# A change to a kernel

A Trainium2 kernel in raw Bass. Each change is traced through the code before it is run; then its result is given, and at the end why.

## The inputs

From the reference program:

~~~python
kernel_name = 'mk_seq_postln_d2_jaxref_r8_1ee4e5'
~~~

The reference program's inputs, by name, type and shape:

~~~text
L0_attn_x: float32 [4, 1024, 128]
L0_attn_W0: float32 [256, 128]
L0_attn_b0: float32 [256]
L0_attn_W1: float32 [256, 128]
L0_attn_b1: float32 [256]
L0_ffn_wg: float32 [8, 128]
L0_ffn_w1: float32 [8, 256, 128]
L0_ffn_w3: float32 [8, 256, 128]
L0_ffn_w2: float32 [8, 128, 256]
L1_attn_Wq: float32 [128, 512]
L1_attn_Wk: float32 [128, 64]
L1_attn_Wv: float32 [128, 64]
L1_attn_Wo: float32 [256, 128]
L1_ffn_gate_w: float32 [8, 128]
L1_ffn_gate_b: float32 [8]
L1_ffn_w1: float32 [8, 128, 256]
L1_ffn_b1: float32 [8, 256]
L1_ffn_w2: float32 [8, 256, 128]
L1_ffn_b2: float32 [8, 128]
~~~

## The kernel

This version passes the check below. Parts that the changes do not touch are left out, as marked.

~~~python
from contextlib import ExitStack
import numpy as np
import concourse.bass as bass
from concourse import mybir
F32 = mybir.dt.float32
F32R = mybir.dt.float32r
ALU = mybir.AluOpType
ACT = mybir.ActivationFunctionType
AX = mybir.AxisListType
P = 128
BATCH = 4
SEQ = 1024
CH = 512
NC = SEQ // CH
NT = SEQ // P
TPC = CH // P
E = 8
HALF = 2
UNITS = NC * E * HALF
LAG = 4
NU, NB, NX = 4, 6, 8
NP = 3
QT = 2
NQ = NT // QT
PAIRS = 5
HEADS, KV, HD = 8, 2, 32
G = HEADS // KV
ROT = HD // 4
RH = ROT // 2
NH = HEADS + KV
QKV = HEADS * HD + 2 * KV * HD
MU = G * TPC * NC
EPS = 1e-5
SCALE = float(HD) ** -0.5
def max_unit(m):
    gc, u = divmod(m, MU)
    g, qc = divmod(gc, NC)
    c, jt = divmod(u, G * TPC)
    return g, jt // TPC, qc * TPC + jt % TPC, c
def summed(k):
    return k // NT * (NT - 1) + k % NT
def unit(n):
    c, eh = divmod(n, E * HALF)
    return c, eh, slice(c * CH, (c + 1) * CH)
def woven(main, side, start, every):
    out, side = [], list(side)
    for n, step in enumerate(main):
        out.append(step)
        if n >= start and (n - start) % every == 0 and side:
            out.append(side.pop(0))
    return out + side
def recurrence_steps():
    out = []
    for k in range(2 * NC):
        out += [("gate", k), ("hidden", k), ("state", k)]
    return out + [("next_x",)] + norm_steps(0) + route_steps(0)
def norm_steps(i):
    out = []
    for c in range(NC):
        out += [("norm_turn", i, c), ("norm_apply", i, c)] + [("norm_back", i, c)] * (i < 3)
    return out
def route_steps(i):
    return [("logits", i), ("choose", i)] + [("weights", i, c) for c in range(NC)]
def first_expert_steps():
    return [("mix0", n) for n in range(UNITS + LAG)]
def second_expert_steps():
    return [("mix1", n) for n in range(UNITS + LAG)]
def project_steps():
    return norm_steps(1) + [("qkv", t) for t in range(NT)] + [("ogate", k) for k in range(KV * NC)]
def head_steps():
    turns = [[("turn_heads", q, n) for n in range(PAIRS)] for q in range(NQ)]
    maxima = [("max", m) for m in range(MU)]
    out = [("stack", 0), ("stack", 1)] + turns[0] + [("stack", 2)] + turns[1] + [("stack", 3)]
    return out + woven(turns[2] + turns[3], maxima[:MU // 2], 0, 1) + maxima[MU // 2:] + [("row", 0)]
def attention_steps():
    out, m = [], MU
    for k in range(KV * NC * NT):
        gc, t = divmod(k, NT)
        for q in range(4):
            if q % 2 == 0:
                out.append(("scores", k, q // 2))
            elif k >= 1 and q == 1:
                out.append(("values", k - 1))
            elif k >= 1:
                out.append(("sum", k - 1))
            for _ in range((2, 1, 2, 1)[q]):
                if gc < KV * NC - 1 and m < MU * (gc + 2):
                    out.append(("max", m))
                    m += 1
        if gc < KV * NC - 1 and t == NT - 2:
            out.append(("row", gc + 1))
        if gc >= 1 and t < 4:
            out.append((("take_out", "denominators", "invert", "gated")[t], gc - 1))
    last = KV * NC - 1
    return out + [("values", KV * NC * NT - 1), ("sum", KV * NC * NT - 1), ("take_out", last)]
def join_steps():
    last = KV * NC - 1
    return [("denominators", last), ("invert", last), ("gated", last)] + [("project_out", c) for c in range(NC)] \
        + norm_steps(2) + route_steps(1)
def last_norm_steps():
    return norm_steps(3) + [("store", c) for c in range(NC)]
def build_network(nc, d, out):
    ctx = ExitStack()
    place = [nc.sbuf_base]
    def sb(name, shape, dt=F32, at=None):
        size = int(np.prod(shape[1:])) * 4
        if at is None:
            place[0] = (place[0] + 31) // 32 * 32
            at, place[0] = place[0], place[0] + size
        t = nc.alloc_sbuf_tensor_at(name, shape, dt, offset=at)
        where[name] = at
        ends.append(at + size)
        return t
    with ctx:
        where, ends = {}, []
        def sem(name):
            return ctx.enter_context(nc.semaphore(name))
        ps = ctx.enter_context(nc.psum_tensor("ps", [P, 8, CH], F32))
# ... lines 119 to 130 left out
        ogate_w = sb("ogate_w", [P, HEADS * HD])
        out_w = sb("out_w", [P, KV, P])
        cos = sb("cos", [P, NT, RH])
        sin = sb("sin", [P, NT, RH])
# ... lines 135 to 155 left out
        wT = [sb(f"wT{i}", [2 * E, SEQ], F32R) for i in range(2)]
        mpart = sb("mpart", [P, KV, G, NT, NC])
        mneg = sb("mneg", [P, KV * NC, G * TPC])
        mrow = sb("mrow", [G * TPC, KV * NC, P], F32R)
        h_last = sb("h_last", [P, 1])
        gT = sb("gT", [P, KV, SEQ])
        rden = sb("rden", [P, TPC, G])
        dsum = sb("dsum", [P, CH])
        val = sb("val", [P, NT, KV * HD])
        qk = sb("qk", [P, NT, NH * HD])
        g_a = sb("g_a", [P, CH], at=where["qk"])
        g_z = sb("g_z", [P, CH], at=where["qk"] + 4 * CH)
        g_s = sb("g_s", [P, CH], at=where["qk"] + 8 * CH)
        hid = sb("hid", [P, SEQ], at=where["qk"] + 12 * CH)
        kT = sb("kT", [3 * HD + 1, KV, SEQ], F32R)
        region = where["kT"]
        qT = sb("qT", [3 * HD + 1, KV * NC, G, CH], F32R)
        stack = sb("stack", [P, 2, QT, NH, 3 * HD], F32R)
        rope = [sb(f"rope{i}", [P, QT, NH, RH]) for i in range(4)]
        prob = [sb(f"prob{n}", [P, G, CH], at=at)
                for n, at in enumerate((where["stack"], where["stack"] + 4 * G * CH, where["xh2"]))]
        psum = [sb(f"psum{n}", [P, 2, CH], at=where[at]) for n, at in enumerate(("xT2", "wT1"))]
        raw = sb("raw", [P, 5, E * 2 * P], at=region)
        e_t = sb("e_t", [P, CH], at=region)
        e_u = sb("e_u", [P, NU, CH], at=region + 4 * CH)
        e_h = sb("e_h", [P, NB, CH], at=region + 4 * CH * (1 + NU))
        e_hh = sb("e_hh", [P, NX, CH], F32R, at=region + 4 * CH * (1 + NU + NB))
        e_hl = sb("e_hl", [P, NX, CH], F32R, at=region + 4 * CH * (1 + NU + NB + NX))
        assert max(ends) <= nc.sbuf_usable_end, (max(ends), nc.sbuf_usable_end)
        RNN, MAXB, OB, SB0 = 4, 0, 2, 5
        DB = (3,) * (KV * NC - 1) + (6,)
        NORM_TURN = {0: 4, 1: 7, 2: 7, 3: 7}
        NORM_BACK = {0: 4, 1: 3, 2: 7}
        ROUTE = {0: 4, 1: 7}
        SPREAD, DOWN, OUTB = 4, 6, 7
        PROJ = (3, 7)
        HEADB = 2
        const_made, vec_const = sem("const_made"), sem("vec_const")
        small_in, raw_in = sem("small_in"), [sem(f"raw_in{n}") for n in range(5)]
        names = [f"norm{i}_{x}" for i in range(4) for x in ("in", "turned", "var", "rstd", "done", "back")]
        names += [f"{x}{i}_made" for i in range(3) for x in ("xh", "xT", "xl")]
        names += [f"route{i}_{x}" for i in range(2) for x in ("mm", "logit", "exp", "weight", "turned", "wT")]
        names += [f"mix{i}_{x}" for i in range(2) for x in ("mm", "act", "h", "hi", "lo", "down")]
        names += """gate_mm gate_made hidden_mm hidden_made gru_state gru_sum vec_step
            hi_made lo_made
            qkv_mm qkv_read rope_done stack_act stack_vec heads_turned headT_made
            ogate_mm ogate_done max_mm max_red max_neg mrow_turned mrow_made mrow_placed
            score_mm prob_made pv_mm pv_read pair_summed third_summed fourth_summed den_mm den_read den_turned rden_made
            rden_mm att_made wo_mm out_stored next_in ones_row""".split()
        s = {n: sem(n) for n in names}
        turn_sems = range(s[names[0]].num, s[names[-1]].num + 1)
        assert len(turn_sems) == len(names)
        raws = [("up0", up_w[0]), ("gate_up", gate_up_w), ("down0", down_w[0]),
                ("up1", up_w[1]), ("down1", down_w[1])]
        PAIR_ORDER = (PAIRS - 1,) + tuple(range(PAIRS - 1))
        def headT(pair, q):
            if pair < G * KV // 2:
                g, j = divmod(2 * pair, G)
                c, half = divmod(q, 2)
                return qT[0:3 * HD, g * NC + c, j:j + 2, half * QT * P:(half + 1) * QT * P]
            return kT[0:3 * HD, :, q * QT * P:(q + 1) * QT * P]
        def turn(steps, b=None, nxt=None):
            held = set(x for st in steps for x in (st[0], st[:2]))
            attention, experts0, experts1 = "scores" in held, "mix0" in held, "mix1" in held
            def ordinal(gc):
                return gc - 1 if gc else (KV * NC - 1 if attention else 0)
            def max_ordinal(m):
                return ordinal(m // MU) * MU + m % MU
            with nc.Block() as block:
                @block.tensor
                def _(pe):
                    def mm3(to, w, k, xhi, xlo, start=True, stop=True):
                        cols = slice(k * P, (k + 1) * P)
                        pe.matmul(to, w[:, 0, cols], xhi, start=start, stop=False)
                        pe.matmul(to, w[:, 1, cols], xhi, start=False, stop=False)
                        return pe.matmul(to, w[:, 0, cols], xlo, start=False, stop=stop)
                    def gate(k):
                        layer, c = divmod(k, NC)
                        if k == 0 and not attention:
                            pe.wait_ge(small_in, SMALL)
                            pe.wait_ge(const_made, 4)
                            pe.wait_ge(vec_const, 3)
                        if k >= 1:
                            pe.wait_ge(s["gru_state"], k)
                        x = (x_seq if layer == 0 else hid)[:, c * CH:(c + 1) * CH]
                        pe.matmul(ps[:, RNN], gru_w[:, layer, 0:P], x, start=True, stop=True)\
                          .then_inc(s["gate_mm"], 1)
                    def hidden(k):
                        layer, c = divmod(k, NC)
                        pe.wait_ge(s["gate_made"], k + 1)
                        x = (x_seq if layer == 0 else hid)[:, c * CH:(c + 1) * CH]
                        pe.matmul(ps[:, RNN], gru_w[:, layer, P:2 * P], x, start=True, stop=True)\
                          .then_inc(s["hidden_mm"], 1)
                    def norm_turn(i, c):
                        pe.wait_ge(s[f"norm{i}_in"], NC if i in (0, 2) else c + 1)
                        if c >= 1:
                            pe.wait_ge(s[f"norm{i}_done"], c)
                            if i in (0, 2):
                                pe.wait_ge(s[f"xT{i}_made"], c)
                        elif i == 1 and experts1:
                            pe.wait_ge(s["route1_wT"], NC)
                        elif i == 3 and "ogate" in held:
                            pe.wait_ge(s["ogate_done"], KV * NC)
                        for t in range(TPC):
                            tok = (c * TPC + t) * P
# ... lines 261 to 263 left out
                    def norm_back(i, c):
                        pe.wait_ge(s[f"norm{i}_done"], c + 1)
                        if c >= 1:
                            pe.wait_ge(s[f"xT{i}_made"], c)
                        for t in range(TPC):
                            mm = pe.transpose(ps[:, NORM_BACK[i], t * P:(t + 1) * P],
                                              x_tok[:, c * TPC + t], ident[:])
                        mm.then_inc(s[f"norm{i}_back"], 1)
                    def logits(i):
                        x = xT[2 * i]
                        pe.wait_ge(s[f"xT{2 * i}_made"], NC)
                        for t in range(NT):
                            mm = pe.matmul(ps[:, ROUTE[i], t * E:(t + 1) * E], x[:, t * P:(t + 1) * P],
                                           route_w[:, i], start=True, stop=True)
                        mm.then_inc(s[f"route{i}_mm"], 1)
                    def weights(i, c):
                        pe.wait_ge(s[f"route{i}_weight"], 1)
                        if c >= 1:
                            pe.wait_ge(s[f"route{i}_wT"], c)
                        for t in range(TPC):
                            mm = pe.transpose(ps[0:2 * E, ROUTE[i], t * P:(t + 1) * P],
                                              wstack[:, c * TPC + t].bitcast(F32), ident[:])
                        mm.then_inc(s[f"route{i}_turned"], 1)
                    def spread(i, n):
                        c, eh, tok = unit(n)
                        m = n // HALF
                        if m >= 2:
                            pe.wait_ge(s[f"mix{i}_h"], 2 * (m - 1))
                        pe.matmul(ps[:, SPREAD + m % 2], pick[:, eh // HALF:eh // HALF + 1].broadcast_to([2 * E, P]),
                                  wT[i][:, tok], start=True, stop=True)
                    def down(i, n):
                        c, eh, tok = unit(n)
                        if eh == 0 and c >= 1:
                            pe.wait_ge(s[f"norm{1 + 2 * i}_in"], c)
                        if n == 0 and i == 0 and attention:
                            pe.wait_ge(s["att_made"], KV * NC)
                        if eh == 0 and i == 1:
                            if c == 0 and experts0:
                                pe.wait_ge(s["norm1_in"], NC)
                            pe.matmul(ps[:, DOWN], down_b[:], wT[1][:, tok].bitcast(F32), start=True, stop=False)
                        pe.wait_ge(s[f"mix{i}_hi"], n + 1)
                        pe.wait_ge(s[f"mix{i}_lo"], n + 1)
                        mm3(ps[:, DOWN], down_w[i], eh, e_hh[:, n % NX], e_hl[:, n % NX],
                            start=i == 0 and eh == 0, stop=eh == E * HALF - 1).then_inc(s[f"mix{i}_down"], 1)
                    def mix0(n):
                        if n == 0:
                            pe.wait_ge(s["route0_wT"], NC)
                            pe.wait_ge(s["xl0_made"], NC)
                            if not attention:
                                pe.wait_ge(s["lo_made"], len(raws))
                        if n == 1 and attention:
                            pe.wait_ge(s["pv_read"], KV * NC)
                        if n < UNITS:
                            c, eh, tok = unit(n)
                            if n % HALF == 0:
                                spread(0, n)
                            if n >= 2:
# ... lines 321 to 341 left out
                    def qkv(t):
                        if t == 0:
                            pe.wait_ge(s["xT1_made"], NC)
                        if t >= 2:
                            pe.wait_ge(s["qkv_read"], t - 1)
                        pe.matmul(ps[:, PROJ[t % 2], 0:QKV], xT[1][:, t * P:(t + 1) * P], qkv_w[:],
                                  start=True, stop=True).then_inc(s["qkv_mm"], 1)
                    def ogate(k):
                        g, c = divmod(k, NC)
                        if k < 2:
                            pe.wait_ge(s["qkv_read"], NT - 1 + k)
                        else:
                            pe.wait_ge(s["ogate_done"], k - 1)
                        pe.matmul(ps[:, PROJ[k % 2]], ogate_w[:, g * P:(g + 1) * P],
                                  xT[1][:, c * CH:(c + 1) * CH], start=True, stop=True).then_inc(s["ogate_mm"], 1)
                    def turn_heads(q, turned):
                        n, pair = q * PAIRS + turned, PAIR_ORDER[turned]
                        if turned == 0:
                            pe.wait_ge(s["stack_act"], 2 * (q + 1))
                            pe.wait_ge(s["stack_vec"], q + 1)
                        if n == 0:
                            pe.wait_ge(s["ogate_done"], KV * NC)
                        if n >= 4:
                            pe.wait_ge(s["headT_made"], n - 3)
                        for j in range(2):
                            for t in range(QT):
                                mm = pe.transpose(ps[0:3 * HD, HEADB + n % 4, (j * QT + t) * P:(j * QT + t + 1) * P],
                                                  stack[:, q % 2, t, 2 * pair + j].bitcast(F32), ident[:])
                        mm.then_inc(s["heads_turned"], 1)
                    def max_(m):
                        g, j, t, c = max_unit(m)
                        n = max_ordinal(m)
                        if m == 0:
                            pe.wait_ge(s["headT_made"], NQ // NC * PAIRS)
                        if m == MU // NC:
                            pe.wait_ge(s["headT_made"], (NQ - 1) * PAIRS + 1)
                        if n >= 2:
                            pe.wait_ge(s["max_red"], n - 1)
                        if m % MU == 0 and ordinal(m // MU) >= 1:
                            pe.wait_ge(s["mrow_made"], ordinal(m // MU))
                        pe.matmul(ps[:, MAXB + m % 2], qT[0:3 * HD, g * NC + t // TPC, j, t % TPC * P:(t % TPC + 1) * P],
                                  kT[0:3 * HD, g, c * CH:(c + 1) * CH], start=True, stop=True)\
                          .then_inc(s["max_mm"], 1)
                    def row(gc):
                        pe.wait_ge(s["max_neg"], ordinal(gc) + 1)
                        pe.transpose(ps[0:G * TPC, MAXB, 0:P], mneg[:, gc], ident[:]).then_inc(s["mrow_turned"], 1)
                    def scores(k, p):
                        gc, t = divmod(k, NT)
                        if t == 0 and p == 0 and gc >= 1:
                            pe.wait_ge(s["mrow_placed"], 16 * (ordinal(gc) + 1))
                        for j in (2 * p, 2 * p + 1):
                            n = k * G + j
                            if n >= 3:
                                pe.wait_ge(s["prob_made"], n - 2)
                            pe.matmul(ps[:, SB0 + n % 3], kT[:, gc // NC, t * P:(t + 1) * P], qT[:, gc, j],
                                      start=True, stop=True).then_inc(s["score_mm"], 1)
                    def values(k):
                        gc, t = divmod(k, NT)
                        g = gc // NC
                        pe.wait_ge(s["prob_made"], G * (k + 1))
                        if t == 0 and gc >= 1:
                            pe.wait_ge(s["pv_read"], gc)
                        for j in range(G):
                            mm = pe.matmul(ps[j * HD:(j + 1) * HD, OB], val[:, t, g * HD:(g + 1) * HD],
                                           prob[k % NP][:, j], start=t == 0, stop=t == NT - 1)
                        mm.then_inc(s["pv_mm"], 1)
                    def denominators(gc):
                        for x in ("pair", "third", "fourth"):
                            pe.wait_ge(s[f"{x}_summed"], (NT - 1) * (gc + 1))
                        if gc >= 1:
                            pe.wait_ge(s["att_made"], gc)
                        for j in range(G):
                            mm = pe.matmul(ps[j * HD:(j + 1) * HD, DB[gc]], ones[:], psum[j // 2][:, j % 2],
                                           start=True, stop=True)
                        mm.then_inc(s["den_mm"], 1)
                    def invert(gc):
                        pe.wait_ge(s["den_read"], gc + 1)
                        for t in range(TPC):
                            mm = pe.transpose(ps[:, DB[gc], t * P:(t + 1) * P], dsum[:, t * P:(t + 1) * P], ident[:])
                        mm.then_inc(s["den_turned"], 1)
                    def gated(gc):
                        pe.wait_ge(s["rden_made"], gc + 1)
                        for t in range(TPC):
                            for j in range(G):
                                mm = pe.matmul(ps[j * HD:(j + 1) * HD, DB[gc], t * P:(t + 1) * P],
                                               rden[:, t, j:j + 1].broadcast_to([P, HD]), ident[:], start=True, stop=True)
                        mm.then_inc(s["rden_mm"], 1)
                    def project_out(c):
                        pe.wait_ge(s["att_made"], KV * NC)
                        if c >= 1:
                            pe.wait_ge(s["norm2_in"], c)
                        for g in range(KV):
                            mm = pe.matmul(ps[:, OUTB], out_w[:, g], gT[:, g, c * CH:(c + 1) * CH],
                                           start=g == 0, stop=g == KV - 1)
                        mm.then_inc(s["wo_mm"], 1)
                    own = dict(gate=gate, hidden=hidden, norm_turn=norm_turn, norm_back=norm_back, logits=logits,
                               weights=weights, mix0=mix0, mix1=mix1, qkv=qkv, ogate=ogate, turn_heads=turn_heads,
                               max=max_, row=row, scores=scores, values=values, denominators=denominators,
                               invert=invert, gated=gated, project_out=project_out)
                    for name, *which in steps:
                        if name in own:
                            own[name](*which)
                @block.scalar
                def _(act):
                    def split(n):
                        act.wait_ge(raw_in[n], 16)
                        act.activation(raws[n][1][:, 0], raw[:, n], ACT.Copy).then_inc(s["hi_made"], 1)
                    def gate(k):
                        layer = k // NC
                        act.wait_ge(s["gate_mm"], k + 1)
                        act.activation(g_z[:], ps[:, RNN], ACT.Tanh, scale=0.5, bias=gru_hb[:, layer, 0:1])\
                           .then_inc(s["gate_made"], 1)
                    def hidden(k):
                        layer = k // NC
                        act.wait_ge(s["hidden_mm"], k + 1)
                        act.activation(g_s[:], ps[:, RNN], ACT.Tanh, scale=0.5, bias=gru_hb[:, layer, 1:2])\
                           .then_inc(s["hidden_made"], 1)
                    def norm_back(i, c):
                        tok = slice(c * CH, (c + 1) * CH)
                        act.wait_ge(s[f"norm{i}_back"], c + 1)
                        if i != 1:
                            act.activation(xh[i][:, tok], ps[:, NORM_BACK[i]], ACT.Copy).then_inc(s[f"xh{i}_made"], 1)
                        act.activation(xT[i][:, tok], ps[:, NORM_BACK[i]], ACT.Copy).then_inc(s[f"xT{i}_made"], 1)
                    def choose(i):
                        act.wait_ge(s[f"route{i}_logit"], 1)
                        act.activation(r8[1][:], r8[0][:], ACT.Exp).then_inc(s[f"route{i}_exp"], 1)
                    def weights(i, c):
                        act.wait_ge(s[f"route{i}_turned"], c + 1)
                        act.activation(wT[i][:, c * CH:(c + 1) * CH], ps[0:2 * E, ROUTE[i]], ACT.Copy)\
                           .then_inc(s[f"route{i}_wT"], 1)
                    def hi(i, n):
                        act.wait_ge(s[f"mix{i}_h"], n + 1)
                        if n >= NX:
                            act.wait_ge(s[f"mix{i}_down"], n - NX + 1)
                        act.activation(e_hh[:, n % NX], e_h[:, n % NB], ACT.Copy).then_inc(s[f"mix{i}_hi"], 1)
                    def mix0(n):
                        if n < UNITS:
                            act.wait_ge(s["mix0_mm"], n + 1)
                            if n >= NU:
                                act.wait_ge(s["mix0_h"], n - NU + 1)
                            act.activation(e_u[:, n % NU], ps[:, 2 * (n % 2)], ACT.Silu).then_inc(s["mix0_act"], 1)
                        if 1 <= n <= UNITS:
                            hi(0, n - 1)
                    def mix1(n):
                        if n == 0 and experts0:
                            act.wait_ge(s["mix0_down"], UNITS)
                        if n < UNITS:
# ... lines 489 to 496 left out
                    def qkv(t):
                        act.wait_ge(s["qkv_mm"], t + 1)
                        act.activation(qk[:, t], ps[:, PROJ[t % 2], 0:NH * HD], ACT.Copy)
                        act.activation(val[:, t], ps[:, PROJ[t % 2], NH * HD:QKV], ACT.Copy).then_inc(s["qkv_read"], 1)
                    def ogate(k):
                        g, c = divmod(k, NC)
                        act.wait_ge(s["ogate_mm"], k + 1)
                        act.activation(gT[:, g, c * CH:(c + 1) * CH], ps[:, PROJ[k % 2]], ACT.Silu)\
                           .then_inc(s["ogate_done"], 1)
                    def stack_(q):
                        if q == 0:
                            act.wait_ge(s["mix1_down" if experts1 else "mix0_down"], UNITS)
                        act.wait_ge(s["rope_done"], q + 1)
                        if q >= 2:
                            act.wait_ge(s["heads_turned"], PAIRS * (q - 1))
                        x = qk[:, q * QT:(q + 1) * QT].rearrange("p t (h f) -> p t h f", f=HD)
                        act.activation(stack[:, q % 2, :, :, 0:HD], x, ACT.Copy).then_inc(s["stack_act"], 1)
                        act.activation(stack[:, q % 2, :, 0:HEADS, 2 * HD:3 * HD], x[:, :, 0:HEADS], ACT.Copy)
                        act.activation(stack[:, q % 2, :, HEADS:NH, HD:2 * HD], x[:, :, HEADS:NH], ACT.Copy)\
                           .then_inc(s["stack_act"], 1)
                    def turn_heads(q, turned):
                        n = q * PAIRS + turned
                        act.wait_ge(s["heads_turned"], n + 1)
                        got = ps[0:3 * HD, HEADB + n % 4].rearrange("p (j t) -> p j t", j=2)
                        act.activation(headT(PAIR_ORDER[turned], q), got, ACT.Copy).then_inc(s["headT_made"], 1)
                    def scores(k, p):
                        for j in (2 * p, 2 * p + 1):
                            act.wait_ge(s["score_mm"], k * G + j + 1)
                            if k >= NP:
                                act.wait_ge(s["pv_mm"], k - NP + 1)
                                act.wait_ge(s[("pair_summed", "pair_summed", "third_summed", "fourth_summed")[j]],
                                            summed(k - NP) + ((k - NP) % NT == 0))
                            act.activation(prob[k % NP][:, j], ps[:, SB0 + (k * G + j) % 3], ACT.Exp, scale=SCALE)\
                               .then_inc(s["prob_made"], 1)
                    def denominators(gc):
                        act.wait_ge(s["den_mm"], gc + 1)
                        if gc >= 1:
                            act.wait_ge(s["den_turned"], gc)
                        act.activation(dsum[:], ps[:, DB[gc]], ACT.Copy).then_inc(s["den_read"], 1)
                    own = dict(split=split, gate=gate, hidden=hidden, norm_back=norm_back, choose=choose,
                               weights=weights, mix0=mix0, mix1=mix1, qkv=qkv, ogate=ogate, stack=stack_,
                               turn_heads=turn_heads, scores=scores, denominators=denominators)
                    for name, *which in steps:
                        if name in own:
                            own[name](*which)
                @block.vector
                def _(vec):
                    chain = [0]
                    def then(ins):
                        chain[0] += 1
                        ins.then_inc(s["vec_step"], 1)
                        vec.wait_ge(s["vec_step"], chain[0])
                    def split(n):
                        vec.wait_ge(s["hi_made"], n + 1)
                        w = raws[n][1]
                        vec.tensor_tensor(w[:, 1], raw[:, n], w[:, 0].bitcast(F32), ALU.subtract)\
                           .then_inc(s["lo_made"], 1)
                    def state(k):
# ... lines 555 to 562 left out
                        to = (hid if layer == 0 else resid)[:, c * CH:(c + 1) * CH]
                        first = 1.0 if c == 0 else hid[:, c * CH - 1:c * CH] if layer == 0 else h_last[:]
                        vec.tensor_tensor_scan(to, g_a[:], g_z[:], first, ALU.mult, ALU.add)\
                           .then_inc(s["gru_state"], 1)
# ... lines 567 to 572 left out
                    def norm_turn(i, c):
# ... lines 574 to 582 left out
                        then(last)
                        vec.tensor_scalar(var_eps[:, cs], mv[:, cs, 1], EPS, None, ALU.add)\
                           .then_inc(s[f"norm{i}_var"], 1)
                    def norm_apply(i, c):
                        vec.wait_ge(s[f"norm{i}_rstd"], c + 1)
                        tile = [ps[:, NORM_TURN[i], t * P:(t + 1) * P] for t in range(TPC)]
                        to = out_tok if i == 3 else x_tok
                        for t in range(TPC * c, TPC * (c + 1)):
                            last = vec.tensor_scalar(to[:, t], tile[t % TPC], mv[:, t, 0:1], rstd[:, t:t + 1],
                                                     ALU.subtract, ALU.mult)
                        last.then_inc(s[f"norm{i}_done"], 1)
                    def norm_back(i, c):
                        if i == 1:
                            return
                        tok = slice(c * CH, (c + 1) * CH)
                        vec.wait_ge(s[f"xT{i}_made"], c + 1)
                        vec.tensor_tensor(xl[i][:, tok], xT[i][:, tok], xh[i][:, tok].bitcast(F32), ALU.subtract)\
                           .then_inc(s[f"xl{i}_made"], 1)
                    def over(x):
                        return x.rearrange("p (t e) -> p t e", e=1).broadcast_to([P, NT, E])
                    def logits(i):
                        lg, pr, mx = r8[0][:], r8[2][:], r1[0][:]
                        vec.wait_ge(s[f"route{i}_mm"], 1)
                        got = ps[:, ROUTE[i], 0:NT * E].rearrange("p (t e) -> p t e", e=E)
                        if i == 0:
                            then(vec.tensor_copy(pr, got))
                        else:
                            bias = route_b[:].rearrange("p (t e) -> p t e", t=1).broadcast_to([P, NT, E])
                            then(vec.tensor_tensor(pr, got, bias, ALU.add))
                        then(vec.tensor_reduce(mx, pr, AX.X, ALU.max))
                        vec.tensor_tensor(lg, pr, over(mx), ALU.subtract).then_inc(s[f"route{i}_logit"], 1)
                    def choose(i):
                        ex, pr, eq, oh1, oh2 = (r[:] for r in r8[1:])
                        sm, m1, v, m2, tmp = (r[:] for r in r1[1:])
                        vec.wait_ge(s[f"route{i}_exp"], 1)
                        then(vec.tensor_reduce(sm, ex, AX.X, ALU.add))
                        then(vec.reciprocal(tmp, sm))
                        then(vec.tensor_tensor(pr, ex, over(tmp), ALU.mult))
                        ranks = rank[:].rearrange("p (t e) -> p t e", t=1).broadcast_to([P, NT, E])
                        def first_of(x, m, oh):
                            then(vec.tensor_reduce(m, x, AX.X, ALU.max))
                            then(vec.tensor_tensor(eq, x, over(m), ALU.is_equal))
                            then(vec.tensor_tensor(eq, eq, ranks, ALU.mult))
                            then(vec.tensor_reduce(v, eq, AX.X, ALU.max))
                            then(vec.tensor_tensor(oh, eq, over(v), ALU.is_equal))
                        first_of(pr, m1, oh1)
# ... lines 629 to 632 left out
                        if i == 0:
                            then(vec.tensor_tensor(sm, m1, m2, ALU.add))
                            then(vec.reciprocal(tmp, sm))
                            then(vec.tensor_tensor(pr, pr, over(tmp), ALU.mult))
                        elif ("logits", 0) in held:
                            vec.wait_ge(s["route0_turned"], NC)
                        then(vec.tensor_copy(wstack[:, :, 0:E], pr))
                        vec.tensor_tensor(wstack[:, :, E:2 * E], pr, wstack[:, :, 0:E].bitcast(F32),
                                          ALU.subtract).then_inc(s[f"route{i}_weight"], 1)
                    def add_down(i, n):
                        c, eh, tok = unit(n)
                        if eh == E * HALF - 1:
                            if i == 0 and ("norm_turn", 2) in held:
                                vec.wait_ge(s["norm2_turned"], NC)
                            if i == 1 and ("norm_turn", 1) in held:
                                vec.wait_ge(s["norm1_turned"], NC)
                            vec.wait_ge(s[f"mix{i}_down"], n + 1)
                            vec.tensor_tensor(resid[:, tok], xT[2 * i][:, tok], ps[:, DOWN], ALU.add)\
                               .then_inc(s[f"norm{1 + 2 * i}_in"], 1)
                    def mix0(n):
                        if n < UNITS:
                            vec.wait_ge(s["mix0_act"], n + 1)
                            then(vec.tensor_tensor(e_t[:], e_u[:, n % NU], ps[:, SPREAD + n // HALF % 2], ALU.mult))
                            if n >= NB:
                                vec.wait_ge(s["mix0_lo"], n - NB + 1)
                            vec.tensor_tensor(e_h[:, n % NB], e_t[:], ps[:, 2 * (n % 2) + 1], ALU.mult)\
                               .then_inc(s["mix0_h"], 1)
                            vec.wait_ge(s["mix0_h"], n + 1)
                        if n >= LAG:
                            add_down(0, n - LAG)
                    def mix1(n):
                        if n == 0 and experts0:
                            vec.wait_ge(s["mix0_lo"], UNITS)
                        if n < UNITS:
# ... lines 667 to 673 left out
                    def stack_(q):
                        cs = slice(q * QT, (q + 1) * QT)
                        vec.wait_ge(s["qkv_read"], QT * (q + 1))
                        if q == 0:
                            vec.wait_ge(s["mix1_down" if experts1 else "mix0_down"], UNITS)
                        if q >= 2:
                            vec.wait_ge(s["heads_turned"], PAIRS * (q - 1))
                        x = qk[:, cs].rearrange("p t (h f) -> p t h f", f=HD)
                        x1, x2 = x[:, :, :, 0:RH], x[:, :, :, RH:ROT]
                        co, si = (w[:, cs].rearrange("p t (h f) -> p t h f", h=1)
                                  .broadcast_to([P, QT, NH, RH]) for w in (cos, sin))
                        x1c, x2s, x2c, x1s = (r[:] for r in rope)
                        vec.tensor_tensor(x1c, x1, co, ALU.mult)
                        vec.tensor_tensor(x2s, x2, si, ALU.mult)
                        vec.tensor_tensor(x2c, x2, co, ALU.mult)
                        then(vec.tensor_tensor(x1s, x1, si, ALU.mult))
                        vec.tensor_tensor(x1, x1c, x2s, ALU.subtract)
                        vec.tensor_tensor(x2, x2c, x1s, ALU.add).then_inc(s["rope_done"], 1)
                        vec.wait_ge(s["rope_done"], q + 1)
                        vec.wait_ge(s["stack_act"], 2 * q + 1)
                        to = stack[:, q % 2]
                        qs, ks = slice(0, HEADS), slice(HEADS, NH)
                        hi = to[:, :, :, 0:HD].bitcast(F32)
                        vec.tensor_tensor(to[:, :, qs, HD:2 * HD], x[:, :, qs], hi[:, :, qs], ALU.subtract)
                        vec.tensor_tensor(to[:, :, ks, 2 * HD:3 * HD], x[:, :, ks], hi[:, :, ks], ALU.subtract)\
                           .then_inc(s["stack_vec"], 1)
                    def max_(m):
                        g, j, t, c = max_unit(m)
                        vec.wait_ge(s["max_mm"], max_ordinal(m) + 1)
                        vec.tensor_reduce(mpart[:, g, j, t, c:c + 1], ps[:, MAXB + m % 2], AX.X, ALU.max)\
                           .then_inc(s["max_red"], 1)
                    def row(gc):
                        n = ordinal(gc)
                        vec.wait_ge(s["max_red"], (n + 1) * MU)
                        vec.tensor_reduce(mneg[:, gc].rearrange("p (j t) -> p j t", j=G),
                                          mpart[:, gc // NC, :, gc % NC * TPC:(gc % NC + 1) * TPC],
                                          AX.X, ALU.max, negate=True).then_inc(s["max_neg"], 1)
                        vec.wait_ge(s["mrow_turned"], n + 1)
                        vec.tensor_copy(mrow[:, gc], ps[0:G * TPC, MAXB, 0:P]).then_inc(s["mrow_made"], 1)
                    def sum_(k):
                        gc, t = divmod(k, NT)
                        if t == 0:
                            return
                        vec.wait_ge(s["prob_made"], G * (k + 1))
                        if t == 1 and gc >= 1:
                            vec.wait_ge(s["den_mm"], gc)
                        if t >= 2:
                            vec.wait_ge(s["fourth_summed"], summed(k) - 1)
                        to = psum[1][:, 1]
                        vec.tensor_tensor(to, to if t >= 2 else prob[(k - 1) % NP][:, 3], prob[k % NP][:, 3], ALU.add)\
                           .then_inc(s["fourth_summed"], 1)
                    def take_out(gc):
                        g, c = divmod(gc, NC)
                        to = gT[:, g, c * CH:(c + 1) * CH]
                        vec.wait_ge(s["pv_mm"], NT * (gc + 1))
                        vec.tensor_tensor(to, to, ps[:, OB], ALU.mult).then_inc(s["pv_read"], 1)
                    def invert(gc):
                        vec.wait_ge(s["den_turned"], gc + 1)
                        one_of_head = ps[:, DB[gc]].rearrange("p (t j f) -> p t j f", t=TPC, j=G)[:, :, :, 0]
                        vec.reciprocal(rden[:], one_of_head).then_inc(s["rden_made"], 1)
                    def gated(gc):
                        g, c = divmod(gc, NC)
                        to = gT[:, g, c * CH:(c + 1) * CH]
                        vec.wait_ge(s["rden_mm"], gc + 1)
                        vec.wait_ge(s["pv_read"], gc + 1)
                        vec.tensor_tensor(to, to, ps[:, DB[gc]], ALU.mult).then_inc(s["att_made"], 1)
                    def project_out(c):
                        tok = slice(c * CH, (c + 1) * CH)
                        vec.wait_ge(s["wo_mm"], c + 1)
                        vec.tensor_tensor(resid[:, tok], xT[1][:, tok], ps[:, OUTB], ALU.add)\
                           .then_inc(s["norm2_in"], 1)
                    own = dict(split=split, state=state, norm_turn=norm_turn, norm_apply=norm_apply,
                               norm_back=norm_back, logits=logits, choose=choose, mix0=mix0, mix1=mix1, stack=stack_,
                               max=max_, row=row, sum=sum_, take_out=take_out, invert=invert,
                               gated=gated, project_out=project_out)
                    for name, *which in steps:
                        if name in own:
                            own[name](*which)
                @block.gpsimd
                def _(pool):
                    def norm_turn(i, c):
                        cs = slice(TPC * c, TPC * (c + 1))
                        pool.wait_ge(s[f"norm{i}_var"], c + 1)
                        pool.tensor_tensor(rstd[:, cs], var_eps[:, cs], minus_half[:], ALU.pow)\
                            .then_inc(s[f"norm{i}_rstd"], 1)
                    def sum_(k):
                        gc, t = divmod(k, NT)
                        if t == 0:
                            return
                        if t == 1 and gc >= 1:
                            pool.wait_ge(s["den_mm"], gc)
                        for name, heads, to in (("pair", slice(0, 2), psum[0][:]), ("third", slice(2, 3), psum[1][:, 0:1])):
                            pool.wait_ge(s["prob_made"], G * k + heads.stop)
                            if t >= 2:
                                pool.wait_ge(s[f"{name}_summed"], summed(k) - 1)
                            pool.tensor_tensor(to, to if t >= 2 else prob[(k - 1) % NP][:, heads],
                                               prob[k % NP][:, heads], ALU.add).then_inc(s[f"{name}_summed"], 1)
                    def lo(i, n):
                        pool.wait_ge(s[f"mix{i}_hi"], n + 1)
                        if n >= NX:
                            pool.wait_ge(s[f"mix{i}_down"], n - NX + 1)
                        pool.tensor_tensor(e_hl[:, n % NX], e_h[:, n % NB], e_hh[:, n % NX].bitcast(F32),
                                           ALU.subtract).then_inc(s[f"mix{i}_lo"], 1)
                    def mix0(n):
                        if 1 <= n <= UNITS:
                            lo(0, n - 1)
                    def mix1(n):
                        if n == 1 and experts0:
                            pool.wait_ge(s["mix0_down"], UNITS)
                        if 1 <= n <= UNITS:
                            lo(1, n - 1)
                    def stack_(q):
                        if q == 0:
                            pool.wait_ge(s["mix1_down" if experts1 else "mix0_down"], UNITS)
                            pool.wait_ge(s["norm1_rstd"], NC)
                            pool.memset(kT[3 * HD:3 * HD + 1].bitcast(F32), 1.0).then_inc(s["ones_row"], 1)
                            pool.wait_ge(s["ones_row"], 1)
                    own = dict(norm_turn=norm_turn, mix0=mix0, mix1=mix1, stack=stack_, sum=sum_)
                    for name, *which in steps:
                        if name in own:
                            own[name](*which)
                @block.sync
                def _(sp):
                    def next_x():
                        sp.wait_ge(s["norm0_in"], NC)
                        sp.dma_start(x_seq[:], d["xT"][nxt]).then_inc(s["next_in"], 16)
                    def row(gc):
                        sp.wait_ge(s["mrow_made"], ordinal(gc) + 1)
                        sp.dma_start(qT[3 * HD:3 * HD + 1, gc].bitcast(F32), mrow[:, gc].bitcast(F32))\
                          .then_inc(s["mrow_placed"], 16)
                    def store(c):
                        sp.wait_ge(s["norm3_done"], c + 1)
                        sp.dma_start(out[b, c], out_tok[:, c * TPC:(c + 1) * TPC]).then_inc(s["out_stored"], 16)
                    own = dict(next_x=next_x, row=row, store=store)
                    for name, *which in steps:
                        if name in own:
                            own[name](*which)
                    rows = sum(st[0] == "row" for st in steps)
                    sp.wait_ge(s["mrow_placed"], 16 * rows)
                    if ("store", 0) in steps:
                        sp.wait_ge(s["out_stored"], 16 * NC)
                    if ("next_x",) in steps:
                        sp.wait_ge(s["next_in"], 16)
        def clear():
            with nc.Block() as block:
                @block.sync
                def _(sp):
                    sp.sem_clear(turn_sems)
# ... lines 822 to 825 left out
        SMALL = 16 * len(small)
        with nc.Block() as block:
            @block.sync
            def _(sp):
                for to, of in small:
                    sp.dma_start(to, of).then_inc(small_in, 16)
                for n in range(0, len(raws)):
                    sp.dma_start(raw[:, n], d[raws[n][0]]).then_inc(raw_in[n], 16)
            @block.vector
            def _(vec):
                vec.memset(ones[:], 1.0)
                vec.memset(minus_half[:], -0.5)
                for e in range(E):
                    last = vec.memset(rank[:, e:e + 1], float(E - e))
                last.then_inc(vec_const, 1)
                vec.wait_ge(const_made, 4)
                vec.tensor_copy(pick[:], pick_f[:]).then_inc(vec_const, 1)
                vec.wait_ge(small_in, SMALL)
                vec.tensor_scalar(gru_hb[:], gru_b[:], 0.5, None, ALU.mult)
                vec.tensor_scalar(gru_w[:, 1], gru_w[:, 1], 0.5, None, ALU.mult).then_inc(vec_const, 1)
            @block.gpsimd
            def _(pool):
                pool.memset(ident[:], 0.0).then_inc(const_made, 1)
                pool.memset(pick_f[:], 0.0).then_inc(const_made, 1)
                pool.wait_ge(const_made, 2)
                pool.affine_select(out=ident[:], in_=ident[:], compare_op=ALU.not_equal, fill=1.0,
                                   base=0, pattern=[[-1, P]], channel_multiplier=1)
                pool.affine_select(out=pick_f[:], in_=pick_f[:], compare_op=ALU.not_equal, fill=1.0,
                                   base=0, pattern=[[-1, E]], channel_multiplier=1).then_inc(const_made, 1)
                pool.wait_ge(const_made, 3)
                pool.affine_select(out=pick_f[:], in_=pick_f[:], compare_op=ALU.not_equal, fill=1.0,
                                   base=-E, pattern=[[-1, E]], channel_multiplier=1).then_inc(const_made, 1)
        splits = [("split", n) for n in range(len(raws))]
        side = woven(recurrence_steps(), splits, 2, 2)
        turn(side + first_expert_steps() + project_steps() + head_steps(), nxt=1)
        clear()
        beside_c = woven(attention_steps(), recurrence_steps(), 24, 8)
        join = join_steps()
        beside_d = woven(woven(first_expert_steps(), join[:3], 0, 1), join[3:], 8, 2)
        beside_e = woven(second_expert_steps(), project_steps(), 0, 2)
        beside_h = woven(head_steps(), last_norm_steps(), 3, 3)
        with nc.Fori(0, BATCH - 1) as b:
            turn(beside_c + beside_d + beside_e + beside_h, b=b, nxt=(b + 2) % BATCH)
            clear()
        turn(attention_steps() + join_steps() + second_expert_steps() + last_norm_steps(), b=BATCH - 1)
def rotary_table():
    inv = (1.0 / np.float32(10000.0) ** (np.arange(0, ROT, 2, dtype=np.float32) / np.float32(ROT)))
    freqs = np.arange(SEQ, dtype=np.float32)[:, None] * inv.astype(np.float32)[None, :]
    split = lambda a: np.ascontiguousarray(a.astype(np.float32).reshape(NT, P, RH).transpose(1, 0, 2))
    return split(np.cos(freqs)), split(np.sin(freqs))
def lay_out(a):
    t = np.ascontiguousarray
    cos, sin = rotary_table()
    by_partition = lambda w: t(w.reshape(-1, HALF, P, P).transpose(2, 0, 1, 3).reshape(P, -1))
    wq, wk, wv = a["L1_attn_Wq"], a["L1_attn_Wk"], a["L1_attn_Wv"]
    return {
        "xT": t(a["L0_attn_x"].transpose(0, 2, 1)),
        "gru_w": t(np.stack([a["L0_attn_W0"].T, a["L0_attn_W1"].T], 1)),
        "gru_b": t(np.stack([a["L0_attn_b0"].reshape(2, P).T, a["L0_attn_b1"].reshape(2, P).T], 1)),
        "route_w": t(np.stack([a["L0_ffn_wg"].T, a["L1_ffn_gate_w"].T], 1)),
        "route_b": t(np.repeat(a["L1_ffn_gate_b"][None], P, 0)),
        "up0": t(a["L0_ffn_w1"].transpose(2, 0, 1).reshape(P, -1)),
        "gate_up": t(a["L0_ffn_w3"].transpose(2, 0, 1).reshape(P, -1)),
# ... lines 889 to 894 left out
        "ogate_w": t(wq[:, HEADS * HD:]),
        "out_w": t(a["L1_attn_Wo"].reshape(KV, P, P).transpose(1, 0, 2)),
        "cos": cos,
        "sin": sin,
    }
def kernel(**inputs):
    import concourse.bacc as _bacc
    from concourse.bass_utils import run_bass_kernel_spmd as _run
    arrays = lay_out({k: np.asarray(v) for k, v in inputs.items()})
    nc = _bacc.Bacc("TRN2", target_bir_lowering=False, num_devices=1, dynamic_dma_scratch_size=1024)
    ins = {k: nc.dram_tensor(f"in_{k}", v.shape, mybir.dt.from_np(v.dtype), kind="ExternalInput").ap()
           for k, v in arrays.items()}
    out = nc.dram_tensor("out", (BATCH, SEQ, P), F32, kind="ExternalOutput").ap()
    build_network(nc, ins, out.rearrange("b (c t p) f -> b c p t f", c=NC, t=TPC))
    r = _run(nc, [{f"in_{k}": v for k, v in arrays.items()}], core_ids=[0])
    return r.results[0]["out"]
~~~

## The check

Each version is built for the chip and then run in the instruction-level simulator with its race detector on. The run must end, and the outputs must be finite and agree with the reference within bounds. A version can fail by a data race, a semaphore race, a deadlock, NaN or inf, wrong values, a read of memory that it has not written, or a refusal by the build. The simulator fills memory that was never written with NaN and refuses most reads of bytes that still belong to an earlier tile. The race detector takes semaphore waits and drains, with what follows from them, as order. Queue order serves between TensorE's matmuls and transposes, except in the row-tile case below; on another engine it does not order a compute instruction's write after an earlier compute instruction's read, whatever the distance. It also counts as data races, when nothing orders them, two engines on one PSUM bank and 32-partition quadrant, reads included; two matmuls from different row tiles of one tiling mode into one bank and quadrant; and two Pool instructions in which different Q7 cores both read or both write the same 16 partitions, the cores being counted from each operand's start partition. A wait on an engine's compute instruction covers its earlier compute instructions. Most reads of SBUF or PSUM bytes last written under another tensor's name are refused, padding included.

## Change 1, to the kernel above

~~~diff
--- before.py
+++ after.py
@@ -183,7 +183,7 @@
         e_hl = sb("e_hl", [P, NX, CH], F32R, at=region + 4 * CH * (1 + NU + NB + NX))
         assert max(ends) <= nc.sbuf_usable_end, (max(ends), nc.sbuf_usable_end)
         RNN, MAXB, OB, SB0 = 4, 0, 2, 5
-        DB = (3,) * (KV * NC - 1) + (6,)
+        DB = (3,) * (KV * NC - 1) + (7,)
         NORM_TURN = {0: 4, 1: 7, 2: 7, 3: 7}
         NORM_BACK = {0: 4, 1: 3, 2: 7}
         ROUTE = {0: 4, 1: 7}
@@ -221,6 +221,25 @@
                 return gc - 1 if gc else (KV * NC - 1 if attention else 0)
             def max_ordinal(m):
                 return ordinal(m // MU) * MU + m % MU
+            max_bank, before = {}, {}
+            inverted = {}
+            den_before = {}
+            last_in, third, dens = {}, None, 0
+            for name, *which in steps:
+                if name == "stack":
+                    third = 6
+                elif name == "scores":
+                    third = None if which[0] >= NT and 1 <= which[0] % NT <= 3 else 3
+                elif name == "denominators":
+                    den_before[which[0]], third = last_in.get(DB[which[0]], 0), None
+                elif name == "gated":
+                    dens += 1
+                elif name == "max":
+                    m = which[0]
+                    max_bank[m] = min((0, 1) if third is None else (0, 1, third), key=lambda x: last_in.get(x, 0))
+                    before[m] = last_in.get(max_bank[m], 0)
+                    last_in[max_bank[m]] = max_ordinal(m) + 1
+                    inverted[m] = dens if max_bank[m] == 3 else 0
             with nc.Block() as block:
                 @block.tensor
                 def _(pe):
@@ -295,8 +314,6 @@
                         c, eh, tok = unit(n)
                         if eh == 0 and c >= 1:
                             pe.wait_ge(s[f"norm{1 + 2 * i}_in"], c)
-                        if n == 0 and i == 0 and attention:
-                            pe.wait_ge(s["att_made"], KV * NC)
                         if eh == 0 and i == 1:
                             if c == 0 and experts0:
                                 pe.wait_ge(s["norm1_in"], NC)
@@ -375,11 +392,13 @@
                             pe.wait_ge(s["headT_made"], NQ // NC * PAIRS)
                         if m == MU // NC:
                             pe.wait_ge(s["headT_made"], (NQ - 1) * PAIRS + 1)
-                        if n >= 2:
-                            pe.wait_ge(s["max_red"], n - 1)
+                        if before[m]:
+                            pe.wait_ge(s["max_red"], before[m])
+                        if inverted[m]:
+                            pe.wait_ge(s["att_made"], inverted[m])
                         if m % MU == 0 and ordinal(m // MU) >= 1:
                             pe.wait_ge(s["mrow_made"], ordinal(m // MU))
-                        pe.matmul(ps[:, MAXB + m % 2], qT[0:3 * HD, g * NC + t // TPC, j, t % TPC * P:(t % TPC + 1) * P],
+                        pe.matmul(ps[:, max_bank[m]], qT[0:3 * HD, g * NC + t // TPC, j, t % TPC * P:(t % TPC + 1) * P],
                                   kT[0:3 * HD, g, c * CH:(c + 1) * CH], start=True, stop=True)\
                           .then_inc(s["max_mm"], 1)
                     def row(gc):
@@ -410,6 +429,8 @@
                             pe.wait_ge(s[f"{x}_summed"], (NT - 1) * (gc + 1))
                         if gc >= 1:
                             pe.wait_ge(s["att_made"], gc)
+                        if den_before[gc]:
+                            pe.wait_ge(s["max_red"], den_before[gc])
                         for j in range(G):
                             mm = pe.matmul(ps[j * HD:(j + 1) * HD, DB[gc]], ones[:], psum[j // 2][:, j % 2],
                                            start=True, stop=True)
@@ -700,7 +721,7 @@
                     def max_(m):
                         g, j, t, c = max_unit(m)
                         vec.wait_ge(s["max_mm"], max_ordinal(m) + 1)
-                        vec.tensor_reduce(mpart[:, g, j, t, c:c + 1], ps[:, MAXB + m % 2], AX.X, ALU.max)\
+                        vec.tensor_reduce(mpart[:, g, j, t, c:c + 1], ps[:, max_bank[m]], AX.X, ALU.max)\
                            .then_inc(s["max_red"], 1)
                     def row(gc):
                         n = ordinal(gc)
@@ -860,8 +881,7 @@
         turn(side + first_expert_steps() + project_steps() + head_steps(), nxt=1)
         clear()
         beside_c = woven(attention_steps(), recurrence_steps(), 24, 8)
-        join = join_steps()
-        beside_d = woven(woven(first_expert_steps(), join[:3], 0, 1), join[3:], 8, 2)
+        beside_d = woven(first_expert_steps(), join_steps(), 2, 2)
         beside_e = woven(second_expert_steps(), project_steps(), 0, 2)
         beside_h = woven(head_steps(), last_norm_steps(), 3, 3)
         with nc.Fori(0, BATCH - 1) as b:
~~~

### Trace

1. Hunks in order.
 - `DB = (3,)*3 + (7,)`: denominators, inverse and gate spread of the last group move from PSUM bank 6 to bank 7.
 - New planning loop in `turn`: per max unit a bank (0, 1 and sometimes 3 or 6), `before` (a `max_red` count), `inverted` (an `att_made` count); per denominators step `den_before`.
 - `down`: the `att_made >= 4` wait at n=0 goes.
 - PE `max_`: waits from the tables, output to `max_bank[m]`. PE `denominators`: an extra `max_red` wait. Vector `max_`: reads `max_bank[m]`.
 - `beside_d`: all 15 join steps woven into the 36 mix0 steps from n=2, every 2.

2. Planning loop, attention. MU=32, and 6 maxima come per k, so a group ends at t=5 (30+2), with `row` at t=6. In a loop turn, units 32..127 have ordinals 0..95 and units 0..31 have 96..127. `last_in` is empty at first, so units 32, 33, 34 take banks 0, 1, 3 with no wait. Unit 35 takes bank 0 with `before`=1, so PE waits `max_red >= 1`, the vector read of unit 32. The vector side walks the same steps, so the counts match. First uses in the block follow the previous block and `clear()`. No other attention step uses 0, 1 or 3 apart from row (0) and denominators (3): scores use 5..7, OB is 2, the recurrence uses 4.

3. Does bank 3 collide with denominators? For gc=1, k=8 has t=0, so `third=3`; k=9..11 give None. Denominators(0) is appended at the end of k=9, after its maxima, and PE waits `max_red >= den_before[0]`, the last bank-3 unit. Invert ends k=10, gated ends k=11, making `dens`=1. At k=12 bank 3 returns; `inverted`=1 makes PE wait `att_made >= 1`, the vector's read of the gate spread. ScalarE's read of that bank precedes it: PE invert waits `den_read`, and the vector invert comes before gated on its queue. gc=2 repeats with 2. In gc=3 there are no maxima, and denominators(2) waits for the last bank-3 unit. Closed.

4. Could those waits make a cycle? Vector `sum(k)` with t=1 waits `den_mm >= gc`, but it is listed at the t=2 iteration, after denominators. Vector gated is listed before any k=12 maximum. No cycle.

5. Row writes bank 0 after `max_neg`, which follows all the group's `max_red`. The next group's first unit waits `mrow_made`, whatever its bank, and later units follow on the PE queue. Bank 0 is guarded.

6. Head, `third=6`. Who used bank 6 last? DOWN, read by the vector `add_down`, all of whose steps precede `stack` in both turns. Unit 0 waits `headT_made >= 10`, which follows `heads_turned` and `stack_vec`; that vector increment covers its earlier reads. Heads use banks 2..5 and norm 3 uses 7. In the loop turn unit 0 takes bank 6 with `before`=0, and units 1, 2 take 0 and 1 with counts at most 96. Mix1's reads of 0 and 1 are covered by the same chain, through `stack_act` for ScalarE. Legal and ordered.

7. Last group in bank 7. Scores put exponent inputs there. PE denominators(3) waits `fourth_summed >= 28`, whose last add waited for `prob_made` of k=31, so ScalarE's reads are over. `last_in.get(7,0)`=0 gives no max wait, and no unit ever uses 7. Project_out writes 7 after `att_made >= 4`. Norm 2 and route 1 come later under their own waits. In the last turn the order is the same without mix0.

8. The removed wait. It kept DOWN (6) off the old denominators bank, which is now 7. Did it also cover scores' reads of bank 6? At mix0 n=1, PE waits `pv_read >= 4`; take_out(3) waits `pv_mm` 32, and each values step waits `prob_made`. So ScalarE's reads end before any down that follows n=1. Lines 321 to 341 of mix0 are left out; `add_down(0, n - LAG)` and the UNITS+LAG steps fit a down at lag 4.

9. Denominators now come after mix0(2) instead of mix0(0). That used to order Pool's sum reads of `prob` before Pool's `e_hl` writes, which lie over them. Bytes from `region`: kT 8192, qT 32768, so stack (prob0) starts at 40960 and prob1 at 49152, ending 57344. e_hl starts at 2048*19=38912. So e_hl[1..4] occupy 40960..49152, inside prob0, and e_hl[5] begins exactly at 49152, in prob1.
 - prob0 is last summed at k=30. Pool's sum(31) itself waits `pair_summed >= 27` and `third_summed >= 27`, counts that k=30 raises. So lo(0,1..4) is ordered after those reads.
 - prob1 is summed at k=31. lo(0,5) waits `mix0_hi` 6, behind `mix0_h` 6, `mix0_act` 6 and `mix0_mm` 6. That matmul belongs to mix0(5), which PE issues after denominators(3) waited both sums to 28. Ordered.
 - The vector's fourth sums precede `mix0_h` on the vector, and PE's value reads precede mix0's matmuls.

10. psum lies on xT2 and wT1; both are rewritten only by norm_back(2) and weights(1), later on chains through PE. mix0 touches neither.

11. Deadlock in the later join? Placement: denominators after mix0(2), invert 4, gated 6, project_out 8 and 10, norm_turn(2,0) 12, apply 14, back 16, norm_turn(2,1) 18, apply 20, back 22, logits 24, choose 26, weights 28 and 30. All 15 fit within n=34. PE gated waits `rden_made`, which the vector makes after mix0(4). Project_out(0) waits vector gated, after vector mix0(6); PE mix0(7) and (8) need at most h from vector steps before that. The tight one is `add_down(0,15)` in vector mix0(19), which waits `norm2_turned >= 2`; PE turns it after mix0(18), before mix0(19). down(0,16) waits `norm1_in >= 1`, and at lag 4 falls in mix0(20). No cycle. Its resid write also comes after project_out's and after the turns' reads.

12. Names: `den_before` has a key for each denominators step run, and `max_bank` for each max step. Closures use their own locals `m` and `name`. No SBUF growth.

13. No fault follows from the printed lines. The riskiest new access is Pool's e_hl[5] over prob1, closed by denominators' `pair_summed`/`third_summed` waits sitting ahead of mix0(5). Next is DOWN in bank 6 without its wait, closed by DB moving to 7 and the `pv_read` wait. The remaining doubt is the unseen mix0 body. The forecast is that the version should pass.

Verdict before the run: it passes the check (chance of passing: 86 in 100).

### Result

The version passed the check.

## Why change 1 passed

A near version deadlocked:

~~~text
DeadlockException: Deadlock detected!
simulate(): machine quiescent with 12 timeline(s) still parked — deadlock:
  Core 0: PE waits for DVE, DVE waits for PE.
  The program has branches, so an instruction said to be still to come may never run.
  Core 0: PE is stuck at I-2038 (EventSemaphore, just before kernel.py:401): att_made (Sem201) is 0 and must be >= 1. DVE I-4877 (TensorTensor, kernel.py:760) would add 1, but comes 48 instructions after I-4788, where DVE is stuck; 7 more instructions would add to it.
[cut]
~~~

From that version to this one (the hunks that bear on the fault; one other is left out):

~~~diff
--- before.py
+++ after.py
@@ -223,22 +223,22 @@
                 return ordinal(m // MU) * MU + m % MU
             max_bank, before = {}, {}
-            last_in, third, reader = {0: 0, 1: 0}, None, {}
-            den_after = {}
+            inverted = {}
+            den_before = {}
+            last_in, third, dens = {}, None, 0
             for name, *which in steps:
                 if name == "stack":
                     third = 6
-                elif name == "scores" or (name == "gated" and which[0] < KV * NC - 1):
-                    third = 3
+                elif name == "scores":
+                    third = None if which[0] >= NT and 1 <= which[0] % NT <= 3 else 3
                 elif name == "denominators":
-                    den_after[which[0]] = last_in.get(3, 0)
-                    third = None
-                if name == "scores" and 1 <= which[0] % NT <= 3 and which[0] >= NT:
-                    third = None
-                if name == "max":
-                    banks = (0, 1) if third is None else (0, 1, third)
+                    den_before[which[0]], third = last_in.get(DB[which[0]], 0), None
+                elif name == "gated":
+                    dens += 1
+                elif name == "max":
                     m = which[0]
-                    max_bank[m] = min(banks, key=lambda x: last_in.get(x, 0))
+                    max_bank[m] = min((0, 1) if third is None else (0, 1, third), key=lambda x: last_in.get(x, 0))
                     before[m] = last_in.get(max_bank[m], 0)
                     last_in[max_bank[m]] = max_ordinal(m) + 1
+                    inverted[m] = dens if max_bank[m] == 3 else 0
             with nc.Block() as block:
                 @block.tensor
@@ -395,6 +395,6 @@
                         if before[m]:
                             pe.wait_ge(s["max_red"], before[m])
-                        if max_bank[m] == 3 and m >= 2 * MU:
-                            pe.wait_ge(s["att_made"], m // MU - 1)
+                        if inverted[m]:
+                            pe.wait_ge(s["att_made"], inverted[m])
                         if m % MU == 0 and ordinal(m // MU) >= 1:
                             pe.wait_ge(s["mrow_made"], ordinal(m // MU))
~~~

The place most likely to break was the `att_made` wait in PE `max_`, which must protect bank 3 without being asked before `gated` can run. Recounting the loop turn: units 32..63 rotate over banks 0, 1, 3, so unit 64, the first at k=8, takes bank 3. The steps that take the bank for the denominators and then free it come later: `denominators(0)` at the end of k=9, `invert(0)` after k=10, `gated(0)` after k=11.

The near version guarded by unit number, `m >= 2 * MU`, and waited `m // MU - 1`, that is 1, at k=8. PE queues `denominators(0)` behind that wait, so the vector multiply that raises `att_made` cannot come. The message says this: `att_made` 0, must be `>= 1`, PE and DVE waiting for each other. DVE likely sits at unit 64's `max_mm` wait.

Here `inverted[m]` is `dens`, the `gated` steps already listed: 0 for unit 64, 1 from k=12, so each wait names an increment earlier in the step list. The other direction, `denominators` writing bank 3 after the maxima's reads, is kept by `den_before` and `max_red`.

The deciding rule comes from the code and the message: a wait must not precede, in its own queue, work its increment needs.

On a chip. No chip run of this version is shown, and a pass in the simulator leaves that open.

The trace in hindsight. Step 3 decided it: bank 3 is used at k=8 and `dens` is 1 only from k=12; step 4 then excludes the cycle. It did not spell out that `inverted[64]` is 0.

Step 2 slips: "apart from row (0) and denominators (3)". `invert` and `gated` also write `DB[gc]`, bank 3; step 3 treats them. The other counts hold on recount: e_hl at 38912, e_hl[5] at 49152, 15 join steps placed at n=2 to 30.

Steps 6, 8, 9 and 11 lean partly on left-out mix0 and mix1 lines; the pass shows for the simulator that the later join neither races nor deadlocks, while PE's lag of 4 stays an inference.

To carry over. When a bank is lent to another job and guarded by a counted wait, count the increments already listed before the waiting step, rather than deriving the count from an index. Then check that what raises the semaphore does not need work queued behind the wait.
